# A change to a kernel

A Trainium2 kernel in raw Bass. Each change is traced through the code before it is run; then its result is given, and at the end why.

## The inputs

From the reference program:

~~~python
kernel_name = 'mk_gnn_resnorm_d2_gnn_r8_237d4e'
~~~

The reference program's inputs, by name, type and shape:

~~~text
x: float32 [6250, 128]
src: int32 [100000]
dst: int32 [100000]
edge_attr_3: float32 [100000, 3]
edge_weight: float32 [100000]
L0_gnn_W_lin: float32 [128, 128]
L0_gnn_Wf1: float32 [50, 128]
L0_gnn_bf1: float32 [128]
L0_gnn_Wf2: float32 [128, 128]
L0_gnn_bf2: float32 [128]
L0_gnn_Wm1: float32 [128, 128]
L0_gnn_bm1: float32 [128]
L0_gnn_Wm2: float32 [128, 128]
L0_gnn_bm2: float32 [128]
L1_gnn_W_up0: float32 [32, 32]
L1_gnn_W_up1: float32 [32, 32]
L1_gnn_mlp_w0: float32 [8, 64]
L1_gnn_mlp_b0: float32 [64]
L1_gnn_mlp_w1: float32 [64, 64]
L1_gnn_mlp_b1: float32 [64]
L1_gnn_mlp_w2: float32 [64, 128]
L1_gnn_mlp_b2: float32 [128]
L1_gnn_W_out0: float32 [64, 32]
L1_gnn_W_out1: float32 [64, 32]
~~~

## The kernel

This version passes the check below. Parts that the changes do not touch are left out, as marked.

~~~python
from contextlib import ExitStack
import math
import numpy as np
import concourse.bass as bass
from concourse import mybir
F32 = mybir.dt.float32
BF16 = mybir.dt.bfloat16
I32 = mybir.dt.int32
I16 = mybir.dt.int16
ALU = mybir.AluOpType
ACT = mybir.ActivationFunctionType
AXES = mybir.AxisListType
P = 128
HALF_CHUNKS = 4
HALF = HALF_CHUNKS * P
SLOTS = 4
# ... lines 17 to 22 stand in the diff
BESSEL = 8
MUL = 32
HIDDEN = 64
AVG_DEGREE = 16.0
SPREAD = 64
ROWS = RADIAL + BESSEL
FAR = 64.0
def padded_edges(edges):
    return -(-edges // (SLOTS * HALF)) * SLOTS * HALF
def pad_receiver(nodes):
    return -(-nodes // P) * P
class Counter:
    def __init__(self, eng=None, it=0):
        self.eng, self.it, self.known = eng, it, {}
    def value(self, scale, offset):
        if self.eng is None:
            return offset
        if (scale, offset) not in self.known:
            self.known[scale, offset] = self.eng.snap(self.it * scale + offset)
        return self.known[scale, offset]
class Half:
    def __init__(self, rel, count, counter=None):
        self.rel, self.count, self.counter = rel, count, counter or Counter()
        self.slot, self.pair_slot, self.parity = rel % SLOTS, rel // 2 % 2, rel % 2
    def real(self):
        return self.counter.eng is not None or 0 <= self.rel < self.count
    def before(self, k):
        return Half(self.rel - k, self.count, self.counter)
    def number(self, scale=1, plus=0):
        return self.counter.value(SLOTS * scale, self.rel * scale + plus)
    def upto(self, back=0):
        return self.counter.value(SLOTS, self.rel + 1 - back)
    def pair_upto(self, back=0):
        return self.counter.value(SLOTS // 2, self.rel // 2 + 1 - back)
    def pair(self):
        return self.counter.value(SLOTS // 2, self.rel // 2)
    def uses(self, scale, back=0):
        return self.counter.value(scale, (self.rel // SLOTS + 1 - back) * scale)
def wait(eng, sem, value):
    if not isinstance(value, int) or value > 0:
        eng.wait_ge(sem, value)
def for_halves(eng, iterations, step, behind):
    count = iterations * SLOTS
    peeled = min(2, iterations)
    for n in range(peeled * SLOTS):
        step(Half(n, count))
    if iterations > peeled:
        with eng.Fori(peeled, iterations) as it:
            counter = Counter(eng, it)
            for s in range(SLOTS):
                step(Half(s, count, counter))
# ... lines 74 to 109 stand in the diff
            step(back(0))
    for_units(eng, nodes, own, 0)
def build(nc, x, src, dst, edge_attr, edge_weight, W_lin, Wf1, bf1, Wf2, bf2, Wm1, bm1, Wm2, bm2,
          W_up0, W_up1, mlp_w0, mlp_b0, mlp_w1, mlp_b1, mlp_w2, mlp_b2, W_out0, W_out1, out, ctx):
    nodes, chans = x.shape
    edges = src.shape[0]
    iterations = edges // (SLOTS * HALF)
# ... lines 117 to 120 left out
    tiles = -(-nodes // P)
    last_unit = -(-nodes // (UNIT_TILES * P)) - 1
    width = tiles * P + P
    all_windows = width // WINDOW
    assert chans == P and pairs <= P and all_windows % 2 == 0
    def sb(name, shape, dt=F32):
        return ctx.enter_context(nc.sbuf_tensor(name, shape, dt))
    def sem(name):
        return ctx.enter_context(nc.semaphore(name))
    def sems(name, n):
        return [sem(f"{name}{i}") for i in range(n)]
    h_dram = nc.dram_tensor("h_table", (nodes, P), F32).ap()
    v_dram = nc.dram_tensor("up_table", (nodes, P), F32).ap()
    near_dram = nc.dram_tensor("near_lengths", (halves, HALF), F32).ap()
    emb_dram = nc.dram_tensor("radial_embedding", (pairs, 2 * BESSEL, HALF), F32).ap()
    x_sb = sb("x_sb", [P, tiles, P])
    sums = sb("sums", [P, 2, width])
    scratch = sums[:, 1, :]
    windows_iota = sb("windows_iota", [P, all_windows * WINDOW], I16)
    iota = sb("iota", [P, WINDOW])
    ident = sb("ident", [P, P])
    ones = sb("ones", [P, 1])
    ones_bf = sb("ones_bf", [3, P], BF16)
    eps = sb("eps", [P, 1])
# ... lines 145 to 156 left out
    cols = sb("cols", [P, 6])
    bf1_c, bf1_s, bm1_c, bm1_s, b0_c, b1_c = (cols[:, i:i + 1] for i in range(6))
# ... lines 159 to 189 left out
    h1 = sb("h1", [P, 2, HALF])
    h2 = sb("h2", [P, 2, HALF])
    msg_flat = msg[:, :, :, :].rearrange("p a b c -> p (a b c)")
    src_f, rel2 = msg_flat[0:pairs, 0:PAIR], msg_flat[0:pairs, PAIR:2 * PAIR]
    rel_f = rel2.rearrange("g (a b) -> g a b", b=HALF)
    def rows_of(like):
        return like[0:pairs, :, :].rearrange("p a b -> p (a b)")
    fits, beyond = rows_of(h1), rows_of(h2)
    unit_in = sb("unit_in", [P, 2, UNIT_TILES, P])
# ... lines 199 to 213 stand in the diff
    s_gathering = sem("s_gathering")
    s_pool = sem("s_pool")
    d_rows = sems("d_rows", 4)
    s_near, d_near = sem("s_near"), sem("d_near")
    d_wlin, d_weights, d_bias = sem("d_wlin"), sem("d_weights"), sem("d_bias")
    d_x, d_bases, d_up = sem("d_x"), sem("d_bases"), sem("d_up")
    d_bparts = sem("d_bparts")
    s_blocks = sem("s_blocks")
    s_dve = sem("s_dve")
    s_own = sem("s_own")
    s_wT, s_wTc = sem("s_wT"), sem("s_wTc")
    s_turn, s_turned = sem("s_turn"), sem("s_turned")
    s_act = sem("s_act")
    s_weights = sem("s_weights")
    s_flag, s_fits = sem("s_flag"), sem("s_fits")
    d_emb = sems("d_emb", 2)
    s_norm = sem("s_norm")
    def unit_sems(phase):
        by_dma = {k: sems(f"{phase}_{k}", 2) for k in ("loaded", "stored")}
        return by_dma | {k: sem(f"{phase}_{k}") for k in
                         ("normed", "turned", "copied", "product", "ready")}
    def dense_sems(phase):
        return {k: sem(f"{phase}_{k}") for k in
# ... lines 237 to 245 stand in the diff
        own = (("squared", "basis", "capped", "exped", "logged", "soft"),
               ("act1", "filt2", "act2", "dots", "scaled", "dot"))[layer]
        return by_dma | {k: sem(f"L{layer}_{k}") for k in
# ... lines 249 to 254 stand in the diff
    def by_chunk(tile_T, h):
        return tile_T[:, :, :].rearrange("p a b -> p (a b)")[:, at(h.number(HALF_CHUNKS), HALF_CHUNKS)]
    @block.gpsimd
    def _(pool):
        g = nc.gpsimd
        g.memset(ident[:], 0.0).then_inc(s_pool, 1)
        pool.wait_ge(s_pool, 1)
        g.affine_select(out=ident[:], in_=ident[:], compare_op=ALU.not_equal, fill=1.0, base=0,
# ... lines 263 to 271 left out
        constant(g.memset(eps[:], LN_EPS))
# ... lines 273 to 296 left out
        def table_stored(sm):
            for s in range(2):
                pool.wait_ge(sm["stored"][s], 16 * (last_unit // 2 + (s <= last_unit % 2)))
        def gather(sm, table):
            def step(h):
                if h.parity == 0:
                    wait(pool, sm["picked"], h.pair_upto())
                wait(pool, sm["msg"], h.upto(SLOTS))
                pool.sem_inc(s_gathering, 1)
                for j in range(HALF_CHUNKS):
                    pick = picks[:, h.pair_slot, (h.parity) * HALF_CHUNKS + j:
                                 (h.parity) * HALF_CHUNKS + j + 1]
                    pool.indirect_dma_start(sent[:, h.slot, j, :], None, table,
                                            bass.IndirectOffsetOnAxis(pick, 0))\
                        .then_inc(sm["landed"][h.slot], 16)
            for_halves(pool, iterations, step, 0)
        table_stored(table0)
        gather(L0, h_dram)
        pool.wait_ge(dense0["first"], last_unit + 1)
        pool.wait_ge(s_norm, 3)
        g.memset(sums[:, :, :], 0.0).then_inc(s_zeroed, 1)
# ... lines 318 to 320 left out
    def _(sp):
        sp.dma_start(src_i[:], src.rearrange("(g e) -> g e", e=PAIR)).then_inc(d_rows[0], 16)
        sp.dma_start(W_lin_sb[:], W_lin).then_inc(d_wlin, 16)
        def load_x(u):
            wait(sp, table0["turned"], u.upto(2))
            rows = x[at(u.tile(P), u.cols), :]
            sp.dma_start(unit_in[0:u.rows, u.slot, 0:u.tiles, :],
                         rows.rearrange("(t p) c -> p t c", p=u.rows))\
                .then_inc(table0["loaded"][u.slot], 16)
        each_unit(sp, nodes, load_x)
        sp.wait_ge(s_near, 1)
        sp.dma_start(near_dram.rearrange("(g a) e -> g (a e)", a=2), wt_rows[:]).then_inc(d_near, 16)
        sp.wait_ge(s_weights, 1)
        for part in range(3):
            sp.dma_start(bias3[part:part + 1, :, :], bparts[:, part, :])\
                .then_inc(d_bparts, 16)
        wt_halves = edge_weight.rearrange("(n e) -> n e", e=HALF)
        whole = nodes // P
        pieces = 4
        assert whole % pieces == 0
        def load_features(piece):
            n = whole // pieces
            some = slice(piece * n, (piece + 1) * n)
            rows = x[some.start * P:some.stop * P, :].rearrange("(t p) c -> p t c", p=P)
            sp.dma_start(x_sb[:, some, :], rows).then_inc(d_x, 16)
            if piece == 0 and nodes % P:
                sp.dma_start(x_sb[0:nodes % P, whole, :], x[whole * P:nodes, :]).then_inc(d_x, 16)
        def load_layer1_weights():
            sp.wait_ge(s_blocks, 1)
            for s in range(2):
                sp.dma_start(w0_sb[s * BESSEL:(s + 1) * BESSEL, s * HIDDEN:(s + 1) * HIDDEN], mlp_w0)\
                    .then_inc(d_up, 16)
                sp.dma_start(w1_sb[s * HIDDEN:(s + 1) * HIDDEN, s * HIDDEN:(s + 1) * HIDDEN], mlp_w1)\
                    .then_inc(d_up, 16)
                sp.dma_start(w2_sb[s * HIDDEN:(s + 1) * HIDDEN, :], mlp_w2).then_inc(d_up, 16)
            sp.dma_start(W_up_sb[0:MUL, 0:MUL], W_up0).then_inc(d_up, 16)
            for c in range(3):
                cs = slice(MUL * (c + 1), MUL * (c + 2))
                sp.dma_start(W_up_sb[MUL + c:P:3, cs], W_up1).then_inc(d_up, 16)
                sp.dma_start(W_out_in[cs, 0, :], W_out1[MUL:2 * MUL, :]).then_inc(d_up, 16)
                sp.dma_start(W_out_in[cs, 1, :], W_out1[0:MUL, :]).then_inc(d_up, 16)
            sp.dma_start(W_out_in[0:MUL, 0, :], W_out0[0:MUL, :]).then_inc(d_up, 16)
            sp.dma_start(W_out_in[0:MUL, 1, :], W_out0[MUL:2 * MUL, :]).then_inc(d_up, 16)
        def move_basis(h):
# ... lines 365 to 369 left out
            read, stored = h.upto(3), h.uses(32, 1)
            if h.real():
                wait(sp, d_emb[g], stored)
                wait(sp, L0["filt1"], read)
                for s in range(2):
                    first = s * SPREAD
                    sp.dma_start(basis[first:first + RADIAL, g, :],
                                 wt_halves[at(h.number(1, s), 1), :].broadcast_to([RADIAL, HALF]))\
                        .then_inc(L0["r_in"][g], 16)
                    sp.dma_start(basis[first + RADIAL:first + ROWS, g, :],
                                 near_dram[at(h.number(1, s), 1), :].broadcast_to([BESSEL, HALF]))\
                        .then_inc(L0["r_in"][g], 16)
            if b.real():
                g = b.pair_slot
                wait(sp, L0["basis"], b.pair_upto())
                for s in range(2):
                    sp.dma_start(emb_dram[at(pair_b, 1), s * BESSEL:(s + 1) * BESSEL, :]
# ... lines 387 to 389 left out
            if h.counter.eng is None and h.pair() < pieces:
# ... lines 391 to 393 left out
        sp.wait_ge(s_const, 9)
        sp.wait_ge(d_near, 16)
        for_halves(sp, iterations, move_basis, 2)
        def load_embedding(h):
            if h.parity:
                return
            g = h.pair_slot
            wait(sp, L1["filt1"], h.pair_upto(2))
            sp.dma_start(emb_in[:, g, :], emb_dram[at(h.pair(), 1), :, :].rearrange("a k e -> (a k) e"))\
                .then_inc(L1["r_in"][g], 16)
# ... lines 404 to 417 stand in the diff
        act.dma_start(dst_i[:], dst.rearrange("(g e) -> g e", e=PAIR)).then_inc(d_rows[1], 16)
        act.dma_start(attr, edge_attr.rearrange("(g e) c -> g (e c)", e=PAIR)).then_inc(d_rows[3], 16)
        act.dma_start(wt_rows[:], edge_weight.rearrange("(g e) -> g e", e=PAIR))\
            .then_inc(d_rows[2], 16)
        act.wait_ge(s_wT, 1)
        a.activation(W_linT[:], bank[6][:, 0:P], ACT.Copy).then_inc(s_wTc, 1)
        def copy_tables(sm, table, scale):
            def step(back):
                u, b = back(0), back(2)
                if u is not None:
                    wait(act, sm["turned"], u.upto())
                    wait(act, sm["product"], u.upto(2))
                    a.activation(unit_T[:, u.slot, 0:u.cols], bank[u.slot][:, 0:u.cols], ACT.Copy)\
                        .then_inc(sm["copied"], 1)
                if b is not None:
                    wait(act, sm["product"], b.upto())
                    wait(act, sm["stored"][b.slot], b.uses(16, 1))
                    rows_b = unit_out[0:b.rows, b.slot, 0:b.tiles, :]
                    a.activation(rows_b, quads[2 + b.slot][0:b.rows, 0:b.tiles, :], ACT.Copy,
                                 scale=scale).then_inc(sm["ready"], 1)
                    wait(act, sm["ready"], b.upto())
                    rows = table[at(b.tile(P), b.cols), :].rearrange("(t p) c -> p t c", p=b.rows)
                    act.dma_start(rows, rows_b).then_inc(sm["stored"][b.slot], 16)
            for_units(act, nodes, step, 2)
        copy_tables(table0, h_dram, 1.0)
        act.wait_ge(s_norm, 1)
        a.activation(norm, norm, ACT.Sqrt).then_inc(s_norm, 1)
        a.preload_act_table_set("natural_log_exp_and_others")
        def pick(sm, h):
            for s in range(2):
                wait(act, sm["landed"][h.slot + s], h.uses(64, 1))
            cols2 = srcT[:, :, :].rearrange("p a b -> p (a b)")[:, at(h.number(HALF_CHUNKS), 2 * HALF_CHUNKS)]
            a.activation(picks[:, h.pair_slot, :], cols2, ACT.Copy)\
                .then_inc(sm["picked"], 1)
        def make_basis(h):
            g = h.pair_slot
            used = slice(0, SPREAD + ROWS)
            rows = basis[used, g, :]
            wait(act, L0["r_in"][g], h.uses(64))
            a.activation(rows, rows, ACT.Square, bias=neg_centers[used, :])\
                .then_inc(L0["squared"], 1)
            wait(act, L0["squared"], h.pair_upto())
            a.activation(rows, rows, ACT.Exp, scale=exp_scale[used, :], bias=exp_bias[used, :])\
                .then_inc(L0["basis"], 1)
        def soft_log(sm, parity, n, cols_n, use):
            wait(act, sm["capped"], use)
            tile_ = soft[:, parity, 0:cols_n]
            a.activation(tile_, tile_, ACT.Exp).then_inc(sm[n[0]], 1)
            wait(act, sm[n[0]], use)
            a.activation(tile_, tile_, ACT.Ln, scale=0.5, bias=half_const[:, :])\
# ... lines 468 to 472 left out
            b = h.before(2)
            if b.real():
                soft_log(L0, b.parity, ("exped", "logged"), HALF, b.upto())
        act.wait_ge(s_turned, 2)
        act.wait_ge(s_weights, 1)
        for_halves(act, iterations, layer0, 2)
# ... lines 479 to 488 stand in the diff
                pick(L1, h)
                g = h.pair_slot
                wait(act, L1["filt1"], h.pair_upto())
                wait(act, L1["filt2"], h.pair_upto(2))
                a.activation(h1[:, g, :], bank[0][:], ACT.Silu, bias=b0_c).then_inc(L1["act1"], 1)
            if h.parity == 1:
                b = h.before(1)
                if b.real():
                    g = b.pair_slot
                    wait(act, L1["filt2"], b.pair_upto())
                    wait(act, L1["filt"], b.upto(3))
# ... lines 500 to 513 stand in the diff
        pe.wait_ge(s_ident, 1)
        pe.wait_ge(d_wlin, 16)
        t_.transpose(bank[6][:, 0:P], W_lin_sb[:], ident[:]).then_inc(s_wT, 1)
        turns = [0]
        def turn_rows(rows):
            if turns[0] >= 2:
                pe.wait_ge(s_turned, turns[0] - 1)
            for j, r in enumerate(rows):
                last = t_.transpose(quads[6 + turns[0] % 2][:, j, 0:pairs], r,
                                    ident[0:pairs, 0:pairs])
            last.then_inc(s_turn, 1)
# ... lines 525 to 539 left out
        def turn_unit(sm, u):
            if sm is table0:
                wait(pe, sm["loaded"][u.slot], u.uses(16))
# ... lines 543 to 545 left out
            for t in range(u.tiles):
                last = t_.transpose(bank[u.slot][:, t * P:t * P + u.rows],
                                    unit_in[0:u.rows, u.slot, t, :], ident[0:u.rows, 0:u.rows])
            last.then_inc(sm["turned"], 1)
        def product_unit(sm, u, weight):
            wait(pe, sm["copied"], u.upto())
            wait(pe, sm["ready"], u.upto(2))
            for t in range(u.tiles):
                last = t_.matmul(quads[2 + u.slot][0:u.rows, t, :],
                                 unit_T[:, u.slot, t * P:t * P + u.rows], weight[:],
                                 start=True, stop=True)
            last.then_inc(sm["product"], 1)
        def tables(sm, weight):
            def step(back):
                if back(0) is not None:
                    turn_unit(sm, back(0))
                if back(1) is not None:
                    product_unit(sm, back(1), weight)
            for_units(pe, nodes, step, 1)
# ... lines 565 to 568 left out
        t_.matmul(bank[6][0:1, 0:1], fits_row[:], ones[0:pairs, :], start=True, stop=True)\
            .then_inc(s_flag, 1)
        def products(out_bank, n_tiles, rows, lhs, weight, which):
            for j in range(n_tiles):
                t_.matmul(out_bank[0:rows, j, :], lhs(j), weight, start=(j == 0), stop=False,
                          skip_group_check=True)
            return t_.matmul(out_bank[0:rows, 0:n_tiles, :], ones_bf[:, 0:rows],
                             bias3[:, which:which + 1, :].broadcast_to([3, n_tiles, P]),
                             start=False, stop=True, skip_group_check=True)
        def window_sums(sm, h, outputs):
# ... lines 579 to 581 left out
            wait(pe, sm["added"], b.upto())
            ps = winps[p][:, :].rearrange("p (k n) -> p k n", n=WINDOW)
            for k in range(outputs):
                for j in range(HALF_CHUNKS):
                    last = t_.matmul(ps[:, k, :], msg[:, p, j, k * P:(k + 1) * P],
                                     onehot[:, p, j, :], start=(j == 0),
                                     stop=(j == HALF_CHUNKS - 1))
            last.then_inc(sm["window"], 1)
        def every_window(sm, ev, h, outputs):
            p = h.parity
            first = h.number(all_windows // 2)
            with pe.Fori(1, all_windows // 2 + 1) as i:
                use = pe.snap(i + first)
                wait(pe, sm["msg"], h.upto())
                for q in range(2):
                    ps = winps[q][:, :].rearrange("p (k n) -> p k n", n=WINDOW)
                    pe.wait_ge(ev["onehot"][q], use)
                    pe.wait_ge(ev["added"][q], use)
                    for k in range(outputs):
                        for j in range(HALF_CHUNKS):
                            last = t_.matmul(ps[:, k, :], msg[:, p, j, k * P:(k + 1) * P],
                                             onehot[:, q, j, :], start=(j == 0),
                                             stop=(j == HALF_CHUNKS - 1))
                    last.then_inc(ev["window"][q], 1)
        def hidden0(h):
# ... lines 607 to 610 left out
            rows = slice(p * SPREAD, p * SPREAD + RADIAL)
            t_.matmul(filtA[h.slot][:, :], Wf1_sb[rows, :], basis[rows, g, :], start=True, stop=True)\
                .then_inc(L0["filt1"], 1)
        def filter0(h):
# ... lines 615 to 618 left out
            products(filtB[p], HALF_CHUNKS, P, lambda j: hid[:, p, j * P:(j + 1) * P], Wf2_sb[:], 0)\
                .then_inc(L0["filt"], 1)
        def hidden1(h):
            g = h.pair_slot
            wait(pe, L1["r_in"][g], h.uses(16))
            b = h.before(2)
            wait(pe, L1["act1"], b.pair_upto())
            t_.matmul(bank[0][:, :], w0_sb[:], emb_in[:, g, :], start=True, stop=True)\
                .then_inc(L1["filt1"], 1)
        def second1(h):
# ... lines 629 to 632 left out
            t_.matmul(bank[1][:, :], w1_sb[:], h1[:, g, :], start=True, stop=True)\
                .then_inc(L1["filt2"], 1)
        def filter1(h):
# ... lines 636 to 639 left out
            rows = slice(p * HIDDEN, (p + 1) * HIDDEN)
            products(filtB[p], HALF_CHUNKS, P, lambda j: h2[rows, g, j * P:(j + 1) * P],
# ... lines 642 to 673 left out
        def tables_read(sm):
            pe.wait_ge(sm["ready"], last_unit + 1)
# ... lines 676 to 684 left out
        def dense_first(u):
            n = u.cols
            wait(pe, dense0["hidden"], u.upto(2))
            t_.matmul(filtA[u.slot][:, 0:n], Wm1_sb[:], sums[:, 0, at(u.tile(P), n)],
                      start=True, stop=True).then_inc(dense0["first"], 1)
        def dense_second(u):
            wait(pe, dense0["added"], u.upto(2))
            wait(pe, dense0["hidden"], u.upto())
            products(filtB[u.slot], u.tiles, u.rows,
                     lambda t: hid[:, u.slot, t * P:t * P + u.rows], Wm2_sb[:], 1)\
                .then_inc(dense0["second"], 1)
        def dense(back):
            if back(0) is not None:
                dense_first(back(0))
            if back(2) is not None:
                dense_second(back(2))
        pe.wait_ge(L0["added"], halves)
        for_units(pe, nodes, dense, 2)
        pe.wait_ge(d_up, 16 * 18)
        tables(table1, W_up_sb)
        tables_read(table1)
        flag = pe.value_load(sorted_flag[0:1, 0:1], min_val=0, max_val=1)
        with pe.If(flag):
# ... lines 708 to 724 stand in the diff
        steps = [0]
        def then(ins):
            steps[0] += 1
            ins.then_inc(s_own, 1)
            dve.wait_ge(s_own, steps[0])
        turned = [0]
        def copy_turn(tile_T):
            for j in (0, 4):
                turned[0] += 1
                dve.wait_ge(s_turn, turned[0])
                v.tensor_copy(tile_T[:, :, j:j + 4].rearrange("p g j -> p j g"),
                              quads[6 + (turned[0] - 1) % 2][:, :, 0:pairs]).then_inc(s_turned, 1)
        for w_sb in (w0_sb, w1_sb, W_up_sb, W_outA, W_outB):
            last = v.memset(w_sb[:], 0.0)
        last.then_inc(s_blocks, 1)
# ... lines 740 to 746 left out
        v.tensor_tensor(rel_f, d3, d3[:, :, 0:1].broadcast_to([pairs, 2, HALF]),
                        ALU.subtract).then_inc(s_dve, 1)
# ... lines 749 to 753 left out
        then(v.tensor_scalar(beyond, wt_rows[:], 1.0, FAR, ALU.is_gt, ALU.mult))
        v.scalar_tensor_tensor(out=wt_rows[:], in0=wt_rows[:], scalar=0.0, in1=beyond, op0=ALU.max,
                               op1=ALU.add).then_inc(s_near, 1)
        dve.wait_ge(s_turned, 12)
        raw = dirT[:, :, :, :].rearrange("p g j c -> p (g j c)")
        then(v.tensor_tensor(squares, raw, raw, ALU.mult))
        v.tensor_reduce(norm, squares.rearrange("p (e c) -> p e c", c=3), AXES.X, ALU.add)\
            .then_inc(s_norm, 1)
        then(v.tensor_scalar(fits, rel2, 0.0, None, ALU.is_ge))
        then(v.scalar_tensor_tensor(out=fits, in0=rel2, scalar=float(WINDOW), in1=fits,
                                    op0=ALU.is_lt, op1=ALU.mult))
        then(v.scalar_tensor_tensor(out=fits, in0=dst_f[:], scalar=float(nodes), in1=fits,
                                    op0=ALU.is_ge, op1=ALU.max))
        v.tensor_reduce(fits_row[:], fits, AXES.X, ALU.min).then_inc(s_fits, 1)
        then(v.memset(sums[:, 0, :], 0.0))
        dve.wait_ge(s_const, 9)
        delta = np.float32(CUTOFF) / np.float32(RADIAL - 1)
        number = neg_centers
        then(v.tensor_scalar(is_radial[:], number[:], float(RADIAL), None, ALU.is_lt))
        then(v.tensor_scalar(is_bessel[:], number[:], float(RADIAL), None, ALU.is_ge))
        then(v.tensor_scalar(exp_bias[:], number[:], -float(RADIAL), -1.0 / (BESSEL - 1), ALU.add,
                             ALU.mult))
        then(v.tensor_tensor(exp_bias[:], exp_bias[:], is_bessel[:], ALU.mult))
        then(v.scalar_tensor_tensor(out=number[:], in0=number[:], scalar=-float(delta),
                                    in1=is_radial[:], op0=ALU.mult, op1=ALU.mult))
        then(v.tensor_tensor(neg_centers[:], number[:], exp_bias[:], ALU.add))
        then(v.tensor_scalar(exp_bias[:], is_bessel[:], 0.5 * math.log(BESSEL), None, ALU.mult))
        then(v.tensor_scalar(exp_scale[:], is_radial[:], -float(1.0 / (2.0 * delta * delta)), None,
                             ALU.mult))
        then(v.scalar_tensor_tensor(out=exp_scale[:], in0=is_bessel[:],
                                    scalar=-0.5 * (BESSEL - 1) ** 2, in1=exp_scale[:],
                                    op0=ALU.mult, op1=ALU.add))
        dve.wait_ge(d_bias, 16 * 9)
        then(v.tensor_scalar(bf1_s, bf1_c, -math.log(2.0), None, ALU.add))
        then(v.tensor_scalar(bm1_s, bm1_c, -math.log(2.0), None, ALU.add))
        b_all = brow[:, :, :].rearrange("a b c -> a (b c)")
        r_all = brest[:, :, :].rearrange("a b c -> a (b c)")
        then(v.tensor_copy(bparts[:, 0, :], b_all))
        then(v.tensor_tensor(r_all, b_all, bparts[:, 0, :], ALU.subtract))
        then(v.tensor_copy(bparts[:, 1, :], r_all))
        then(v.tensor_tensor(r_all, r_all, bparts[:, 1, :], ALU.subtract))
# ... lines 795 to 799 left out
        then(v.tensor_scalar(norm, norm, 1e-12, None, ALU.add))
        then(v.reciprocal(norm, norm))
        v.tensor_tensor(raw.rearrange("p (e c) -> p e c", c=3), raw.rearrange("p (e c) -> p e c", c=3),
                        norm.rearrange("p (e a) -> p e a", a=1).broadcast_to([P, all_chunks, 3]),
                        ALU.mult).then_inc(s_norm, 1)
# ... lines 805 to 813 left out
        def add_window(sm, h, outputs, base):
# ... lines 815 to 817 left out
            wait(dve, sm["added"], b.upto())
            here = sums[:, 0:outputs, at(base, WINDOW)]
            v.tensor_tensor(here, here, ps[:, 0:outputs, :], ALU.add).then_inc(sm["added"], 1)
        def cap0(h):
# ... lines 822 to 825 left out
            v.tensor_scalar(soft[:, p, :], filtA[h.slot][:, :], bf1_c, EXP_CAP, ALU.add, ALU.min)\
# ... lines 827 to 835 left out
        def msg0(h):
            p = h.parity
            wait(dve, L0["filt"], h.upto())
            wait(dve, L0["landed"][h.slot], h.uses(64))
# ... lines 840 to 843 left out
        def msg1(h):
# ... lines 845 to 851 left out
            wait(dve, L1["landed"][h.slot], h.uses(64))
            v.tensor_tensor(dots[:, p], vec, dirs, ALU.mult).then_inc(L1["dots"], 1)
# ... lines 854 to 873 left out
        def loop_layer(step, lag):
# ... lines 875 to 882 left out
            peeled = min(2, iterations)
            def steps_of(halves_, first, values):
                for i, h in enumerate(halves_):
                    step(h, values[i + first] if i + first >= 0 else None)
            for it in range(peeled):
# ... lines 888 to 890 left out
            if iterations > peeled:
                with dve.Fori(peeled, iterations) as it:
                    counter = Counter(dve, it)
                    values = load_bases(counter.value(SLOTS, -lag), SLOTS)
                    steps_of([Half(s, count, counter) for s in range(SLOTS)], 0, values)
# ... lines 896 to 915 left out
        def every_window(sm, ev, h, outputs):
            first = h.number(all_windows // 2)
# ... lines 918 to 927 left out
            with dve.Fori(1, all_windows // 2 + 1) as i:
# ... lines 929 to 933 left out
                for q in range(2):
                    ps = winps[q][:, :].rearrange("p (k n) -> p k n", n=WINDOW)
                    here = sums[:, 0:outputs, bass.ds(i * (2 * WINDOW) + (q - 2) * WINDOW, WINDOW)]
                    dve.wait_ge(ev["window"][q], more)
                    v.tensor_tensor(here, here, ps[:, 0:outputs, :], ALU.add)\
                        .then_inc(ev["added"][q], 1)
            dve.sem_inc(sm["window"], 1)
            dve.wait_ge(ev["added"][1], h.number(all_windows // 2, all_windows // 2 + 1))
            dve.sem_inc(sm["added"], 1)
# ... lines 943 to 955 left out
        with dve.Else():
            for q in range(2):
                dve.sem_inc(every[0]["window"][q], 1)
                dve.sem_inc(every[0]["added"][q], 1)
            for_halves(dve, iterations, layer0_any, 0)
        def norm_stats(sm, u, moved):
            rows = slice(0, u.rows)
            here = x_sb[rows, at(u.tile(), u.tiles), :]
            v.tensor_tensor(here, filtB[u.slot][rows, 0:u.tiles, :], here, ALU.add)\
                .then_inc(sm["added"], 1)
            wait(dve, sm["added"], u.upto())
            dve.sem_inc(s_measuring, 1)
            for t in range(u.tiles):
                last = v.bn_stats(stats[rows, u.slot, t, :],
                                  x_sb[rows, at(u.tile(1, t), 1), :].rearrange("p a c -> p (a c)"))
            last.then_inc(sm["stats"], 1)
            wait(dve, sm["stats"], u.upto())
            v.tensor_scalar(all_stats[rows, at(u.tile(), u.tiles), :], stats[rows, u.slot, 0:u.tiles],
                            1.0, None, ALU.mult).then_inc(moved, 1)
        def dense(back):
            u = back(0)
            if u is not None:
                n = u.cols
                wait(dve, dense0["hidden"], u.upto(2))
                wait(dve, dense0["first"], u.upto())
                v.tensor_scalar(soft[:, u.slot, 0:n], filtA[u.slot][:, 0:n], bm1_c, EXP_CAP,
                                ALU.add, ALU.min).then_inc(dense0["capped"], 1)
            u = back(1)
            if u is not None:
                n = u.cols
                wait(dve, dense0["soft_l"], u.upto())
                wait(dve, dense0["second"], u.upto(2))
                v.scalar_tensor_tensor(out=hid[:, u.slot, 0:n], in0=filtA[u.slot][:, 0:n],
                                       scalar=bm1_s, in1=soft[:, u.slot, 0:n], op0=ALU.add,
# ... lines 990 to 996 stand in the diff
        for k, w_sb in enumerate((W_outA, W_outB)):
            v.tensor_scalar(w_sb[0:MUL, 0:MUL], W_out_in[0:MUL, k, :], out_scale, None, ALU.mult)
            for c in range(3):
                cs = slice(MUL * (c + 1), MUL * (c + 2))
                last = v.tensor_scalar(w_sb[cs, MUL + c:P:3], W_out_in[cs, k, :],
                                       out_scale * (root3 if k else 1.0), None, ALU.mult)
        last.then_inc(s_weights, 1)
# ... lines 1004 to 1030 stand in the diff
            for t in range(u.tiles):
                last = normalise(u, unit_in[rows, u.slot, t, :], t)
            last.then_inc(table1["normed"], 1)
            wait(dve, table1["normed"], u.upto())
            v.tensor_scalar(x_sb[rows, at(u.tile(), u.tiles), :],
                            unit_in[rows, u.slot, 0:u.tiles, :], 1.0, None, ALU.mult)
        each_unit(dve, nodes, norm_rows)
        dve.wait_ge(s_zeroed, 1)
        flag = dve.value_load(sorted_flag[0:1, 0:1], min_val=0, max_val=1)
        with dve.If(flag):
            loop_layer(layer1, 6)
        with dve.Else():
            for q in range(2):
# ... lines 1044 to 1061 stand in the diff
    x = np.ascontiguousarray(inputs["x"])
    nodes = x.shape[0]
    edges = inputs["src"].shape[0]
    more = padded_edges(edges) - edges
    arrays = {"x": x}
    for name, fill in (("src", 0), ("dst", pad_receiver(nodes)), ("edge_attr_3", 0),
                       ("edge_weight", 0)):
# ... lines 1069 to 1085 left out
~~~

## The check

Each version is built for the chip and then run in the instruction-level simulator with its race detector on. The run must end, and the outputs must be finite and agree with the reference within bounds. A version can fail by a data race, a semaphore race, a deadlock, NaN or inf, wrong values, a read of memory that it has not written, or a refusal by the build. The simulator fills memory that was never written with NaN and refuses most reads of bytes that still belong to an earlier tile.

## Change 1, to the kernel above

~~~diff
--- before.py
+++ after.py
@@ -17,6 +17,7 @@
 PAIR = 2 * HALF
 WINDOW = 128
 UNIT_TILES = 4
+WIDE = 4
 LN_EPS = 1e-5
 EXP_CAP = 40.0
 RADIAL, CUTOFF = 50, 5.0
@@ -74,36 +75,37 @@
     for n in range(count, count + behind):
         step(Half(n, count))
 class Unit:
-    def __init__(self, rel, tiles, rows, counter=None):
+    def __init__(self, rel, tiles, rows, group, counter=None):
         self.rel, self.tiles, self.rows, self.counter = rel, tiles, rows, counter or Counter()
-        self.slot = rel % 2
+        self.group, self.slot, self.wide_slot = group, rel % 2, rel % group
         self.cols = tiles * P if rows == P else rows
     def upto(self, back=0):
-        return self.counter.value(2, self.rel + 1 - back)
+        return self.counter.value(self.group, self.rel + 1 - back)
     def uses(self, scale, back=0):
-        return self.counter.value(scale, (self.rel // 2 + 1 - back) * scale)
+        return self.counter.value(scale, (self.rel // self.group + 1 - back) * scale)
     def tile(self, scale=1, plus=0):
-        return self.counter.value(2 * UNIT_TILES * scale, self.rel * UNIT_TILES * scale + plus)
-def fixed_unit(number, nodes):
+        return self.counter.value(self.group * UNIT_TILES * scale,
+                                  self.rel * UNIT_TILES * scale + plus)
+def fixed_unit(number, nodes, group):
     if number < 0 or number * UNIT_TILES * P >= nodes:
         return None
     left = nodes - number * UNIT_TILES * P
     tiles = min(UNIT_TILES, -(-left // P))
     assert tiles == 1 or left >= tiles * P
-    return Unit(number, tiles, min(P, left))
-def for_units(eng, nodes, step, behind):
-    whole = nodes // (UNIT_TILES * P) // 2
+    return Unit(number, tiles, min(P, left), group)
+def for_units(eng, nodes, step, behind, group=2):
+    whole = nodes // (UNIT_TILES * P) // group
     units = -(-nodes // (UNIT_TILES * P))
-    peeled = min(2, whole)
-    for n in range(2 * peeled):
-        step(lambda k: fixed_unit(n - k, nodes))
+    peeled = min(4 // group, whole)
+    for n in range(group * peeled):
+        step(lambda k: fixed_unit(n - k, nodes, group))
     if whole > peeled:
         with eng.Fori(peeled, whole) as it:
             counter = Counter(eng, it)
-            for s in range(2):
-                step(lambda k: Unit(s - k, UNIT_TILES, P, counter))
-    for n in range(2 * whole, units + behind):
-        step(lambda k: fixed_unit(n - k, nodes))
+            for s in range(group):
+                step(lambda k: Unit(s - k, UNIT_TILES, P, group, counter))
+    for n in range(group * whole, units + behind):
+        step(lambda k: fixed_unit(n - k, nodes, group))
 def each_unit(eng, nodes, step):
     def own(back):
         if back(0) is not None:
@@ -199,15 +201,20 @@
     unit_T = sb("unit_T", [P, 2, UNIT_TILES * P])
     unit_out = sb("unit_out", [P, 2, UNIT_TILES, P])
     stage = sent[:, :, :, :].rearrange("p (s k) j c -> p s k (j c)", k=2)
-    stats = sb("stats", [P, 2, UNIT_TILES, 6])
+    rows_out = [h[:, q, :].rearrange("p (t c) -> p t c", c=P) for h in (h1, h2) for q in range(2)]
+    stats = sb("stats", [P, WIDE, UNIT_TILES, 6])
     all_stats = sb("all_stats", [P, tiles, 6])
     moments = sb("moments", [P, 3, tiles])
     rstd = sb("rstd", [P, tiles])
+    mean_var = sb("mean_var", [P, WIDE, UNIT_TILES, 2])
+    inverse = sb("inverse", [P, WIDE, UNIT_TILES])
+    offset = sb("offset", [P, WIDE, UNIT_TILES])
     bank = [ctx.enter_context(nc.psum_tensor(f"bank{i}", [P, HALF], F32)) for i in range(8)]
     quads = [b[:, :].rearrange("p (j c) -> p j c", j=4) for b in bank]
     filtA = [bank[i] for i in (0, 1, 6, 7)]
     filtB = quads[2:4]
     winps = bank[4:6]
+    outps = quads[2:6]
     s_const = sem("s_const")
     s_ident = sem("s_ident")
     s_measuring = sem("s_measuring")
@@ -237,9 +244,10 @@
                 ("staged", "first", "capped", "soft_e", "soft_l", "hidden", "second", "added", "stats")}
     table0, table1 = unit_sems("tab0"), unit_sems("tab1")
     dense0, dense1 = dense_sems("den0"), dense_sems("den1")
-    s_var, s_rstd = sems("s_var", 2), sems("s_rstd", 2)
-    s_out = sems("s_out", 2)
-    s_ynorm = sem("s_ynorm")
+    s_var, s_rstd = sem("s_var"), sem("s_rstd")
+    s_out = sems("s_out", WIDE)
+    norm1 = {k: sem(f"norm1_{k}") for k in
+             ("begun", "stats", "moments", "log", "inverse", "dve", "act")}
     s_zeroed = sem("s_zeroed")
     def edge_sems(layer):
         by_dma = {"r_in": sems(f"L{layer}_r_in", 2), "landed": sems(f"L{layer}_landed", SLOTS)}
@@ -249,6 +257,8 @@
                          ("picked", "filt1", "filt", "msg", "window", "added") + own}
     L0, L1 = edge_sems(0), edge_sems(1)
     every = [{k: sems(f"every{n}_{k}", 2) for k in ("onehot", "window", "added")} for n in range(2)]
+    def act_from(u):
+        return u.tiles - u.tiles // 2
     block = ctx.enter_context(nc.Block())
     def at(start, size):
         return slice(start, start + size) if isinstance(start, int) else bass.ds(start, size)
@@ -404,14 +414,21 @@
         for s in range(2):
             sp.wait_ge(d_emb[s], 32 * iterations)
         for_halves(sp, iterations, load_embedding, 0)
-        def store_out(u):
-            wait(sp, s_ynorm, u.upto())
+        def store_out(back):
+            u = back(0)
+            if u is None:
+                return
+            for by in ("dve", "act"):
+                wait(sp, norm1[by], u.upto())
             rows = out[at(u.tile(P), u.cols), :]
             sp.dma_start(rows.rearrange("(t p) c -> p t c", p=u.rows),
-                         unit_out[0:u.rows, u.slot, 0:u.tiles, :]).then_inc(s_out[u.slot], 16)
-        each_unit(sp, nodes, store_out)
-        for s in range(2):
-            sp.wait_ge(s_out[s], 16 * (last_unit // 2 + (s <= last_unit % 2)))
+                         rows_out[u.wide_slot][0:u.rows, 0:u.tiles, :])\
+                .then_inc(s_out[u.wide_slot], 16)
+        for s in range(WIDE):
+            sp.sem_inc(s_out[s], 16)
+        for_units(sp, nodes, store_out, 0, WIDE)
+        for s in range(WIDE):
+            sp.wait_ge(s_out[s], 16 * (1 + last_unit // WIDE + (s <= last_unit % WIDE)))
     @block.scalar
     def _(act):
         a = nc.scalar
@@ -479,10 +496,8 @@
         def dense_log(u):
             soft_log(dense0, u.slot, ("soft_e", "soft_l"), u.cols, u.upto())
         each_unit(act, nodes, dense_log)
-        def root(i):
-            act.wait_ge(s_var[i], last_unit + 2)
-            a.activation(rstd[:], moments[:, 1, :], ACT.Sqrt, bias=eps[:, :]).then_inc(s_rstd[i], 1)
-        root(0)
+        act.wait_ge(s_var, last_unit + 2)
+        a.activation(rstd[:], moments[:, 1, :], ACT.Sqrt, bias=eps[:, :]).then_inc(s_rstd, 1)
         copy_tables(table1, v_dram, 1.0 / math.sqrt(MUL))
         def layer1(h):
             if h.parity == 0 and h.real():
@@ -500,14 +515,37 @@
                     a.activation(h2[:, g, :], bank[1][:], ACT.Silu, bias=b1_c)\
                         .then_inc(L1["act2"], 1)
         for_halves(act, iterations, layer1, 0)
-        def stage_sums(u):
-            wait(act, dense1["second"], u.upto(2))
-            n = u.cols
-            a.activation(stage[:, u.slot, :, 0:n], sums[:, :, at(u.tile(P), n)], ACT.Copy)\
-                .then_inc(dense1["staged"], 1)
+        def finish(back):
+            u, r, f = back(0), back(2), back(3)
+            if u is not None:
+                wait(act, dense1["second"], u.upto(2))
+                n = u.cols
+                a.activation(stage[:, u.slot, :, 0:n], sums[:, :, at(u.tile(P), n)], ACT.Copy)\
+                    .then_inc(dense1["staged"], 1)
+            if r is not None:
+                rows, q = slice(0, r.rows), slice(0, r.tiles)
+                wait(act, norm1["moments"], r.upto())
+                inv = inverse[rows, r.wide_slot, q]
+                a.activation(inv, mean_var[rows, r.wide_slot, q, 1], ACT.Ln, bias=eps[rows, :])\
+                    .then_inc(norm1["log"], 1)
+                wait(act, norm1["log"], r.upto())
+                a.activation(inv, inv, ACT.Exp, scale=-0.5).then_inc(norm1["inverse"], 1)
+            if f is not None:
+                rows = slice(0, f.rows)
+                wait(act, norm1["dve"], f.upto())
+                wait(act, s_out[f.wide_slot], f.uses(16))
+                for t in range(act_from(f), f.tiles):
+                    last = a.activation(rows_out[f.wide_slot][rows, t, :],
+                                        outps[f.wide_slot][rows, t, :], ACT.Identity,
+                                        scale=inverse[rows, f.wide_slot, t:t + 1],
+                                        bias=offset[rows, f.wide_slot, t:t + 1])
+                if act_from(f) < f.tiles:
+                    last.then_inc(norm1["act"], 1)
+                else:
+                    act.sem_inc(norm1["act"], 1)
+        a.preload_act_table_set("natural_log_exp_and_others")
         act.wait_ge(L1["added"], halves)
-        each_unit(act, nodes, stage_sums)
-        root(1)
+        for_units(act, nodes, finish, 3, WIDE)
     @block.tensor
     def _(pe):
         t_ = nc.tensor
@@ -708,17 +746,24 @@
             for_halves(pe, iterations, layer1, 5)
         with pe.Else():
             for_halves(pe, iterations, layer1_any, 0)
-        def outputs(u):
+        def outputs(back):
+            u = back(0)
+            if u is None:
+                return
             wait(pe, dense1["staged"], u.upto())
-            wait(pe, dense1["added"], u.upto(2))
+            wait(pe, norm1["dve"], u.upto(WIDE))
+            wait(pe, norm1["act"], u.upto(WIDE))
             for t in range(u.tiles):
                 for k, w in enumerate((W_outA, W_outB)):
-                    last = t_.matmul(filtB[u.slot][0:u.rows, t, :],
+                    last = t_.matmul(outps[u.wide_slot][0:u.rows, t, :],
                                      stage[:, u.slot, k, t * P:t * P + u.rows], w[:],
-                                     start=(k == 0), stop=(k == 1))
+                                     start=(t == k == 0), stop=False, skip_group_check=True)
             last.then_inc(dense1["second"], 1)
+            t_.matmul(outps[u.wide_slot][0:u.rows, 0:u.tiles, :], ident[0:u.rows, 0:u.rows],
+                      x_sb[0:u.rows, at(u.tile(), u.tiles), :], start=False, stop=True,
+                      skip_group_check=True).then_inc(dense1["added"], 1)
         pe.wait_ge(s_weights, 2)
-        each_unit(pe, nodes, outputs)
+        for_units(pe, nodes, outputs, 0, WIDE)
     @block.vector
     def _(dve):
         v = nc.vector
@@ -990,7 +1035,7 @@
                                        op1=ALU.max).then_inc(dense0["hidden"], 1)
             if back(3) is not None:
                 wait(dve, dense0["second"], back(3).upto())
-                norm_stats(dense0, back(3), s_var[0])
+                norm_stats(dense0, back(3), s_var)
         dve.wait_ge(d_up, 16 * 18)
         out_scale = 1.0 / (math.sqrt(2 * MUL) * AVG_DEGREE)
         root3 = math.sqrt(3.0)
@@ -1004,27 +1049,25 @@
         dve.wait_ge(d_x, 16 * (4 + bool(nodes % P)))
         then(v.memset(all_stats[:], 0.0))
         for_units(dve, nodes, dense, 3)
-        def invert(i):
-            mean, var, diff = (moments[:, m, :] for m in range(3))
-            even, odd = all_stats[:, :, 1], all_stats[:, :, 4]
-            dve.wait_ge(s_var[i], last_unit + 1)
-            then(v.tensor_tensor(mean, even, odd, ALU.add))
-            then(v.tensor_scalar(mean, mean, 0.5, None, ALU.mult))
-            then(v.tensor_tensor(diff, even, mean, ALU.subtract))
-            then(v.tensor_tensor(diff, diff, diff, ALU.mult))
-            then(v.tensor_tensor(var, all_stats[:, :, 2], all_stats[:, :, 5], ALU.add))
-            v.scalar_tensor_tensor(out=var, in0=var, scalar=1.0 / P, in1=diff, op0=ALU.mult,
-                                   op1=ALU.add).then_inc(s_var[i], 1)
-            dve.wait_ge(s_rstd[i], 1)
-            v.reciprocal(rstd[:], rstd[:]).then_inc(s_rstd[i], 1)
-            dve.wait_ge(s_rstd[i], 2)
+        mean, var, diff = (moments[:, m, :] for m in range(3))
+        even, odd = all_stats[:, :, 1], all_stats[:, :, 4]
+        dve.wait_ge(s_var, last_unit + 1)
+        then(v.tensor_tensor(mean, even, odd, ALU.add))
+        then(v.tensor_scalar(mean, mean, 0.5, None, ALU.mult))
+        then(v.tensor_tensor(diff, even, mean, ALU.subtract))
+        then(v.tensor_tensor(diff, diff, diff, ALU.mult))
+        then(v.tensor_tensor(var, all_stats[:, :, 2], all_stats[:, :, 5], ALU.add))
+        v.scalar_tensor_tensor(out=var, in0=var, scalar=1.0 / P, in1=diff, op0=ALU.mult,
+                               op1=ALU.add).then_inc(s_var, 1)
+        dve.wait_ge(s_rstd, 1)
+        v.reciprocal(rstd[:], rstd[:]).then_inc(s_rstd, 1)
+        dve.wait_ge(s_rstd, 2)
         def normalise(u, target, t):
             rows = slice(0, u.rows)
             col = u.tile(1, t)
             return v.tensor_scalar(target, x_sb[rows, at(col, 1), :].rearrange("p a c -> p (a c)"),
                                    moments[rows, 0, at(col, 1)],
                                    rstd[rows, at(col, 1)], ALU.subtract, ALU.mult)
-        invert(0)
         def norm_rows(u):
             rows = slice(0, u.rows)
             wait(dve, table1["turned"], u.upto(2))
@@ -1044,18 +1087,33 @@
                 dve.sem_inc(every[1]["window"][q], 1)
                 dve.sem_inc(every[1]["added"][q], 1)
             for_halves(dve, iterations, layer1_any, 0)
-        def residual1(u):
-            wait(dve, dense1["second"], u.upto())
-            norm_stats(dense1, u, s_var[1])
-        each_unit(dve, nodes, residual1)
-        invert(1)
-        def finish(u):
-            rows = slice(0, u.rows)
-            wait(dve, s_out[u.slot], u.uses(16, 1))
-            for t in range(u.tiles):
-                last = normalise(u, unit_out[rows, u.slot, t, :], t)
-            last.then_inc(s_ynorm, 1)
-        each_unit(dve, nodes, finish)
+        def finish(back):
+            u, f = back(0), back(1)
+            if u is not None:
+                rows, w = slice(0, u.rows), u.wide_slot
+                wait(dve, dense1["added"], u.upto())
+                dve.sem_inc(norm1["begun"], 1)
+                for t in range(u.tiles):
+                    last = v.bn_stats(stats[rows, w, t, :], outps[w][rows, t, :])
+                last.then_inc(norm1["stats"], 1)
+                wait(dve, norm1["stats"], u.upto())
+                dve.sem_inc(norm1["begun"], 1)
+                for t in range(u.tiles):
+                    last = v.bn_aggr(mean_var[rows, w, t, :], stats[rows, w, t, :])
+                last.then_inc(norm1["moments"], 1)
+            if f is not None:
+                rows, w, q = slice(0, f.rows), f.wide_slot, slice(0, f.tiles)
+                wait(dve, norm1["inverse"], f.upto())
+                v.scalar_tensor_tensor(out=offset[rows, w, q], in0=mean_var[rows, w, q, 0],
+                                       scalar=-1.0, in1=inverse[rows, w, q], op0=ALU.mult,
+                                       op1=ALU.mult)
+                wait(dve, s_out[w], f.uses(16))
+                for t in range(act_from(f)):
+                    last = v.tensor_scalar(rows_out[w][rows, t, :], outps[w][rows, t, :],
+                                           mean_var[rows, w, t, 0:1], inverse[rows, w, t:t + 1],
+                                           ALU.subtract, ALU.mult)
+                last.then_inc(norm1["dve"], 1)
+        for_units(dve, nodes, finish, 1, WIDE)
 def kernel(**inputs):
     import concourse.bacc as bacc
     from concourse.bass_utils import run_bass_kernel_spmd
~~~

### Trace

1. Hunks in order.
- `WIDE = 4` is added.
- `Unit` gains `group` and `wide_slot`. `for_units` takes `group`, and the peel becomes `4 // group`.
- `rows_out` views h1 and h2. `stats` grows, `mean_var`, `inverse` and `offset` are new, and `outps = quads[2:6]` covers banks 2 to 5.
- `s_var` and `s_rstd` become single, `s_out` has four, `norm1` has seven, and `s_ynorm` goes. `act_from` is new.
- SP: `store_out` stores from `rows_out`, and `s_out` is pre-incremented by 16.
- ACT: `finish` does the staging, Ln/Exp, and the second half of the tiles.
- PE: `outputs` writes `outps` and adds the residual by an identity matmul.
- DVE: `invert(1)`, `residual1` and the old finish are replaced by bn_stats, bn_aggr and the first half of the tiles.

2. Do the old loops keep their numbers? With group 2, peeled is `min(2, whole)` and the range is `2 * peeled`, as before. `upto`, `uses` and `tile` scale by 2. Nothing moves for table0, table1 and dense0.

3. Group 4: units 0 to 3 are peeled. The loop starts at it=1, where rel runs 0..3 minus k. For rel=-1, `upto()` is 4*1+0=4 (unit 3), `uses(16)` is 16*1+(-1//4+1)*16=16, wide_slot is 3 and tile is 16-4=12. For rel=-3, unit 1 has slot 1. A middle trip with it=2, s=0 is unit 8, whose `upto(WIDE)` is 8+1-4=5. The tail starts at 4*whole and runs to units+behind with `fixed_unit`. The pipeline joins up.

4. What is the last unit? `all_windows % 2 == 0` with all_windows = tiles+1 makes tiles odd, while `whole % pieces == 0` makes nodes//P a multiple of 4. So nodes % P is not zero, and the last unit has one tile and fewer than 128 rows. Here `act_from` = 1-0 = 1: DVE does tile 0 and ACT takes `act.sem_inc(norm1["act"], 1)`. That branch needs its own step (12).

5. PSUM reuse at the start: PE writes bank 2 for unit 0 and bank 4 for unit 2. The winps and filtB readers are DVE's layer 1 steps. PE waits for `dense1["staged"]`, and ACT's first staging follows `act.wait_ge(L1["added"], halves)`. The last add comes after the last message on DVE, so all those reads are over. The unsorted branch raises "added" after its own wait on `ev["added"][1]`.

6. Accumulation: `start=(t == k == 0)` is true only for t=0, k=0. That clears the bank's bits on the written quadrants. For t=1, k=0 the bits are clear, so it overwrites; k=1 adds. The identity matmul spans u.tiles*128 columns, at most 512, every one already written, so it adds x_sb. K = M = u.rows matches `ident[0:rows, 0:rows]`. "second" fires before the residual and releases only stage; "added" fires on the residual, and DVE waits for that.

7. Does PE see the normalised x_sb? `norm_rows` writes x_sb without an increment, but DVE's queue is strict FIFO and its later layer 1 increments reach PE before `outputs`. Closed by `L1["added"]` through "staged".

8. Bank sharing at unit n: DVE bn_stats reads bank(n) after "added"; DVE's half and ACT's half read the same bank f. ACT begins after `wait(act, norm1["dve"], f.upto())`, which fires on DVE's last read. DVE's next reads are on another bank. PE rewrites the bank only after dve and act reach n-3, which covers unit n-4. No two engines meet in one bank.

9. Small buffers. `stats` to bn_aggr waits "stats". `mean_var` is read by ACT after "moments". Ln to Exp waits "log". DVE reads `inverse` after "inverse". `offset` is written by DVE before its last tensor_scalar, and FIFO makes the "dve" increment cover it. Rewrites: bn_aggr(u) follows the inverse(u-4) wait. Ln(r) follows moments(r), issued after DVE's half of r-4. `offset(f)` follows inverse(f), which ACT issued after its half of f-4. All hold.

10. `rows_out` is h1/h2, last read by PE in layer 1 before "added" of unit 0, so both writers are behind it. Reuse: `wait(dve, s_out[w], f.uses(16))` asks 16 at first use, met by SP's `sem_inc(s_out[s], 16)`, and 32 for unit 4 after the store of unit 0. The store cannot issue before both halves passed their waits, so only one source can meet each value. The final wait 16*(1+last//4+(s<=last%4)) equals one plus the stores of that slot. The Trainium skill's "DMA: Bandwidth & Descriptors" says a DMA semaphore must be 0 at first DMA use; 16 is a multiple of 16 and the waits count it, but the rule is bent, and some risk stays.

11. Deadlock: DVE step n needs added(n), then inverse(n-1). ACT gives inverse(n-1) at step n+1, after staged(n+1), which needs second(n-1), and after its half of n-3 at step n, which needs dve(n-3) from DVE step n-2. PE's unit n needs act(n-4), given at ACT step n-1. SP may lag by up to four units: its store of unit n-4, which both writers of unit n wait for, needs only dve(n-4) and act(n-4). No cycle. Operands: Ln, Exp, Identity and Copy are served by the preloaded set or its fillers; bias and scale are [rows,1]; var+eps is positive, and exp(-0.5 ln) is the reciprocal root. bn_aggr replaces the hand-made combination with mean and variance of 128 values. Growth is 448 bytes per partition; the total is not printed.

12. The `sem_inc` branch. Let L be the last unit. ACT step L+2: Ln/Exp for L, then two activations for L-1, the second incrementing "act". Step L+3: wait dve >= L+1, wait s_out, then `act.sem_inc`. Does dve(L) imply that the activations of L-1 finished? DVE needed inverse(L), issued before them, so no. SP's `wait(sp, norm1["act"], u.upto())` for L-1 asks L. If the sequencer's increment may pass the activations, it supplies that value early, and the store reads half-written rows. "PSUM — Partial Sum Buffer" warns of exactly this for a sequencer increment trailing an engine instruction. PE is untouched, since it asks at most L-3.

13. Does the check see it? The two increments come from one engine in program order, and whether `sem_inc` is modelled as following the earlier activation's completion depends on unseen builder and detector behaviour. The printed passing code does not settle it: `dve.sem_inc(sm["window"], 1)` follows in-flight adds but on another semaphore.

14. Weighing: indices, banks, buffers, values and progress all close. One live concern remains, the trailing `act.sem_inc` on the one-tile last unit, with the pre-loaded `s_out` a lesser one. If the detector separates sequencer from engine, the first failure would be a semaphore race at SP's wait for unit L-1. If increments of one engine are kept in order, nothing fails. The riskiest new access is ACT's read of `outps` and `offset`, closed by `wait(act, norm1["dve"], f.upto())`. The forecast leans narrowly to a pass.

Verdict before the run: it passes the check (chance of passing: 60 in 100).

### Result

The version failed with a semaphore race.

~~~text
SemaphoreRace: SP (I-6131) waits for semaphore $180 norm1_act >= 12, which can be met by Activation (I-1324) (incremented it to 12) and also by Activation (I-1327) (incremented it to 13): on hardware the wait may pass after either.
~~~

## Trying a fix

Step 12 found it, with L = 12: SP's wait for unit 11 asks `norm1_act >= 12`; I-1324 raises it to 12, while I-1327, the trailing `act.sem_inc`, raises it to 13. The repair must order that increment after the activation's completion, by a wait before it.

~~~diff
--- before.py
+++ after.py
@@ -543,4 +543,5 @@
                     last.then_inc(norm1["act"], 1)
                 else:
+                    wait(act, norm1["act"], f.upto(1))
                     act.sem_inc(norm1["act"], 1)
         a.preload_act_table_set("natural_log_exp_and_others")
~~~

For unit 12, `f.upto(1)` is 12, so ACT holds the increment to 13 until the activations of unit 11 have raised the count to 12. They are already issued and need nothing later, so no deadlock arises. With a single unit the value is 0 and the wait is skipped. What remains is a second fault hidden by the first, such as the pre-incremented `s_out` or a value outside its bounds; both look sound in the code. Chance of passing: 86 in 100.

The patched version passed the check.

The pass confirms that the reported race is gone and that the preloaded `s_out` and the values stay within the check; the patched version was not run on a chip. The patch cures the fault. ACT now waits for its own earlier activations before the bare increment, which the one-tile last unit reaches once. The statement that the repair must order the increment after the activation's completion by a wait before it was too strict: an explicit drain of ACT before it would serve too. The printed lines show no other place to mend.

## Why change 1 failed

The rule is in the Trainium skill's "PSUM — Partial Sum Buffer": an increment attached to an engine instruction fires at its completion, while one run by the sequencer waits only for earlier instructions to be dispatched. Before the change SP waited on `s_ynorm`, which DVE raised only by `last.then_inc(s_ynorm, 1)`. A chip is exposed too: SP could store tiles 2 and 3 of the unit before the last from `rows_out` before ACT has written them. No run shown tells how often.

The trace in hindsight. Step 12 had the fault complete. Step 13 then let it go, saying that the outcome "depends on unseen builder and detector behaviour", and step 14 leaned to a pass.

The assumption left standing was that increments written in order on one engine might count as ordered by completion. The page that step 12 itself cited denies this for a sequencer increment, so the fault on a chip needed nothing unseen to settle it; only whether the detector models it was open, and the run shows that it does.

Step 10's "so only one source can meet each value" is right for `s_out`, yet its claim about both halves shows only that ACT had passed its waits, not that it had finished. The preloaded `s_out` that step 10 flagged and step 14 ranked as a lesser concern was not reported, and the patched version keeps it.

To carry over. When a branch for an empty share of work replaces `last.then_inc` by a bare `sem_inc` on the same semaphore, check that it is ordered after the completion of the previous engine-attached increments that a consumer's wait counts, or after that wait itself. If it is ordered after neither, it can stand in for one of them at the consumer's wait.
